# A change to a kernel

A Trainium2 kernel in raw Bass. Each change is traced through the code before it is run; then its result is given, and at the end why.

## The inputs

From the reference program:

~~~python
kernel_name = 'mk_conv_attn_hybrid_d4_conv_nhwc256_r4_a59cac'
~~~

The reference program's inputs, by name, type and shape:

~~~text
x: float32 [2, 16, 16, 64]
L0_conv_qkv_w: float32 [64, 192]
L0_conv_qkv_b: float32 [192]
L0_conv_rpb: float32 [8, 13, 13]
L0_conv_proj_w: float32 [64, 64]
L0_conv_proj_b: float32 [64]
L0_conv_g1_w: float32 [64, 16]
L0_conv_g1_b: float32 [16]
L0_conv_g2_w: float32 [16, 1]
L0_conv_g2_b: float32 [1]
L0_conv_ln_g: float32 [64]
L0_conv_ln_b: float32 [64]
L1_conv_gamma: float32 [64]
L1_conv_beta: float32 [64]
L1_conv_Wq: float32 [64, 64]
L1_conv_bq: float32 [64]
L1_conv_Wk: float32 [64, 64]
L1_conv_bk: float32 [64]
L1_conv_Wv: float32 [64, 64]
L1_conv_bv: float32 [64]
L1_conv_Wp: float32 [64, 64]
L1_conv_bp: float32 [64]
L2_attn_Wqkv: float32 [3, 64, 192]
L2_attn_Wproj: float32 [64, 64]
L2_attn_bproj: float32 [64]
L2_ffn_gate_w: float32 [64, 8]
L2_ffn_gate_b: float32 [8]
L2_ffn_W1: float32 [8, 64, 128]
L2_ffn_b1: float32 [8, 128]
L2_ffn_W2: float32 [8, 128, 64]
L2_ffn_b2: float32 [8, 64]
L3_attn_fc_w: float32 [64, 64]
L3_attn_fc_b: float32 [64]
L3_attn_score_w: float32 [64]
L3_ffn_U_i: float32 [64, 64]
L3_ffn_V_i: float32 [64, 64]
L3_ffn_b_i: float32 [64]
L3_ffn_U_f: float32 [64, 64]
L3_ffn_V_f: float32 [64, 64]
L3_ffn_b_f: float32 [64]
L3_ffn_U_c: float32 [64, 64]
L3_ffn_V_c: float32 [64, 64]
L3_ffn_b_c: float32 [64]
L3_ffn_U_o: float32 [64, 64]
L3_ffn_V_o: float32 [64, 64]
L3_ffn_b_o: float32 [64]
~~~

## The kernel

This version passes the check below. Parts that the changes do not touch are left out, as marked.

~~~python
from contextlib import ExitStack
import concourse.bass as bass
from concourse import mybir
F32 = mybir.dt.float32
BF16 = mybir.dt.bfloat16
F16 = mybir.dt.float16
U32 = mybir.dt.uint32
ALU = mybir.AluOpType
ACT = mybir.ActivationFunctionType
AX = mybir.AxisListType
P = 128
B, SIDE, C = 2, 16, 64
N = SIDE * SIDE
HALVES = N // P
HEADS, HD, K = 8, 8, 7
BAND = 11
KEYS = BAND * SIDE
KCH = KEYS // 2
KROW0 = (0, SIDE - BAND)
APAD, BPAD = 4, 9
AROWS, BCOLS = 2 * K - 1 + 2 * APAD, 2 * K - 1 + 2 * BPAD
E, HID = 8, 128
DIL = (1, 2, 3)
UP_FIRST = 5
PADT = 3
CHUNK = 8
LAST = 32
STEPS_IN_BODY = 2 * CHUNK
HSCALE = 256.0
VSCALE = 16.0
PRE = HSCALE * VSCALE
GRID = 8192.0
GATES = "gio"
WSCALE = 256.0
OUTSIDE = -1.0e30
WARM_UP = 9
CONST = dict(ident=P, centre=P, means=B)
LATER = dict(group=P, eighths=96, dup0=P, diff=P, iota=E, onehot=E * P)
W0 = dict(q=P, k=P, v=P, g1=32, g2=P, proj0=C, proj1=C)
W1 = dict(q=P, k=P, v=P, p=P)
W2 = {f"{n}{d}": P for d in range(3) for n in "qkv"} | dict(proj=P)
# ... lines 42 to 44 left out
VEC = ["bq0", "bk0", "bv0_0", "bv0_1", "bp0", "g1b", "g2b", "lng", "lnb", "gamma", "beta", "bq1", "bk1", "bv1", "bp1",
       "bp2", "fcb"] + [f"b1_{e}" for e in range(E)] + [f"b2_{e}" for e in range(E)]
VECS = {n: 1 for n in VEC} | dict(gateb=E, heads=HEADS // 2)
def width(columns):
    return sum(columns.values())
def cols(tile, columns, name):
    at = 0
    for n, w in columns.items():
        if n == name:
            return tile[:, at:at + w]
        at += w
    raise KeyError(name)
def build(nc, x, const, later, vec, positions, w0, w1, w2, w3, w4, w5, out):
    with ExitStack() as ctx:
        def sb(name, shape, dt=F32):
            return ctx.enter_context(nc.sbuf_tensor(name, shape, dt))
        semaphores = {}
        def on(name):
            if name not in semaphores:
                semaphores[name] = ctx.enter_context(nc.semaphore("s_" + name))
            return semaphores[name]
        banks = [ctx.enter_context(nc.psum_tensor(f"banks{i}", [P, 2, 512], F32)) for i in range(4)]
        bank = [banks[i // 2][:, i % 2] for i in range(8)]
        cst, ltr = sb("cst", [P, width(CONST)]), sb("ltr", [P, width(LATER)])
        vcs = sb("vcs", [P, width(VECS)])
        w0s, w1s, w2s = sb("w0s", [P, width(W0)]), sb("w1s", [P, width(W1)]), sb("w2s", [P, width(W2)])
        w3s, w4s, w5s = sb("w3s", [P, width(W3)]), sb("w4s", [P, width(W4)]), sb("w5s", [P, width(W5)])
        rel = sb("rel", [P, HEADS // 2, HALVES, 2, KEYS])
        def c(name):
            for tile, columns in ((cst, CONST), (ltr, LATER)):
                if name in columns:
                    return cols(tile, columns, name)
        def v(name):
            return cols(vcs, VECS, name)
        xf = sb("xf", [P, N])
        q0 = sb("q0", [P, N])
        km = sb("km", [P, HEADS // 2, N])
        k0 = sb("k0", [P, N])
        vch = sb("vch", [KCH, 2 * HALVES, B * HEADS, 32])
        g1 = sb("g1", [32, N])
        g2bh, bq0s = sb("g2bh", [P, 1]), sb("bq0s", [P, 1])
        gate = sb("gate", [P, N])
        gateh = sb("gateh", [P, N])
        sc = sb("sc", [P, 4, 2, KEYS])
        pr = sb("pr", [P, 5, 2, KEYS])
        nmx = sb("nmx", [P, 32])
        sums = sb("sums", [P, 32])
# ... lines 92 to 129 left out
        PARTS = B * 2 * E
# ... lines 131 to 153 left out
        ysum = sb("ysum", [P, N])
        stored = (slice(0, N - LAST), slice(N - LAST, N))
        ident = c("ident")
        norm_bank, var_bank = ({n: (bank[3 * (n == 5) + i], bank[3 * (n == 5) + i + 1]) for n in range(1, 6)} for i in (0, 2))
        half = [slice(h * P, (h + 1) * P) for h in range(HALVES)]
        up_to = [banks[k] for k in (0, 3, 2, 0, 3, 0, 3, 0)]
        up_after = [0, 0, 0, 1, 2, 4, 5, 6]
# ... lines 161 to 163 left out
        UNITS = [(b, qt, 2 * half + j) for half in range(2) for qt in range(HALVES) for b in range(B) for j in range(2)]
        NU = len(UNITS)
        PER_HALF = NU // 4
# ... lines 167 to 170 left out
        def _(sp):
            sp.dma_start(xf[:], x).then_inc(on("x_in"), 16)
            for pair in range(HEADS // 2):
                sp.dma_start(rel[:, pair], positions[:, pair]).then_inc(on("rel_in%d" % pair), 16)
                if pair == 0:
                    sp.dma_start(cst[:], const).then_inc(on("const_in"), 16)
            for w, name, dram in ((ltr, "later_in", later), (w1s, "w1_in", w1), (w2s, "w2_in", w2), (w3s, "w3_in", w3),
                                  (w5s, "w5_in", w5), (w4s, "w4_in", w4)):
                sp.dma_start(w[:], dram).then_inc(on(name), 16)
            for part, made in zip(stored, ("ysum_most", "ysum_last")):
                sp.wait_ge(on(made), 1)
                sp.dma_start(out[:, part], ysum[:, part]).then_inc(on("out"), 16)
            sp.wait_ge(on("out"), 16 * len(stored))
        @block.gpsimd
        def _(pool):
# ... lines 186 to 195 left out
            pool.tensor_copy(idb[:], ident).then_inc(on("idb_ready"), 1)
            pool.wait_ge(on("later_in"), 16)
            pool.tensor_copy(oneh[:], c("onehot")[0:PARTS]).then_inc(on("oneh_ready"), 1)
            pool.wait_ge(on("w5_in"), 16)
            vw = w5s[:, 3 * P:6 * P]
            flat = vparts[:].rearrange("p a g m -> p a (g m)")
            for part in (slice(0, 3 * P), slice(6 * P, 9 * P)):
                pool.tensor_scalar(w5s[:, part], w5s[:, part], PRE, None, ALU.mult).then_inc(on("ub_scaled"), 1)
            pool.tensor_scalar(vsc[:], vw, VSCALE, None, ALU.mult).then_inc(on("v_split"), 1)
            pool.wait_ge(on("v_split"), 1)
            pool.tensor_copy(flat[:, 0], vsc[:]).then_inc(on("v_split"), 1)
            pool.wait_ge(on("v_split"), 2)
            pool.tensor_tensor(vrest[:], vsc[:], flat[:, 0], ALU.subtract).then_inc(on("v_split"), 1)
            pool.wait_ge(on("v_split"), 3)
            pool.tensor_copy(flat[:, 1], vrest[:]).then_inc(on("v_parts"), 1)
            pool.wait_ge(on("t2"), HALVES)
            for e in range(E):
                pool.wait_ge(on("weighted"), e + 1 + (e == E - 1))
                if e:
                    pool.wait_ge(on("t3_part"), e)
                pool.tensor_tensor(t3part[:, e], t3part[:, e - 1] if e else t2[:], ye[:, e], ALU.add)\
                    .then_inc(on("t3_part"), 1)
            most = stored[0]
            pool.wait_ge(on("h_ready"), N - LAST)
            pool.wait_ge(on("t4"), HALVES)
            pool.tensor_tensor(ysum[:, most], hs[:, most], t4[:, most], ALU.add).then_inc(on("ysum_most"), 1)
        @block.scalar
        def _(act):
            asked = [0]
            def ask_table(function):
                asked[0] += 1
                act.activation(junk[:, asked[0]:asked[0] + 1], epsc[:, 0:1], function).then_inc(on("table"), 1)
            act.dma_start(w0s[:], w0).then_inc(on("w0_in"), 16)
            act.dma_start(vcs[:], vec).then_inc(on("vec_in"), 16)
            act.wait_ge(on("eps_set"), 1)
            ask_table(ACT.Tanh)
            act.wait_ge(on("q0_mm"), 1)
            act.wait_ge(on("bq0s"), 1)
            act.activation(q0[:], bank[0][:, 0:N], ACT.Identity, scale=HD ** -0.5,
                           bias=bq0s[:]).then_inc(on("q0"), 1)
            act.wait_ge(on("g1_mm"), 1)
            act.wait_ge(on("vec_in"), 16)
            act.activation(g1[:], bank[7][0:32, N:2 * N], ACT.Relu, bias=v("g1b")[0:32]).then_inc(on("g1_ready"), 1)
            def numerators(u):
                act.wait_ge(on("neg_max"), 2 * u + 2)
                if u >= 5:
                    act.wait_ge(on("p_turned"), u - 4)
                for h in range(2):
                    k = 2 * u + h
                    act.activation(pr[:, u % 5, h], sc[:, u % 4, h], ACT.Exp, bias=nmx[:, k:k + 1], scale=-1.0,
                                   accum_out=sums[:, k:k + 1]).then_inc(on("p_ready"), 1)
            def turned_copy(u):
                act.wait_ge(on("p_turned"), u + 1)
                if u >= 4 and u % 2 == 0:
                    act.wait_ge(on("pv_mm"), u // 2 - 1)
                act.activation(pt[:, u % 4].rearrange("p a c -> p (a c)"), bank[4 + u % 2][0:KCH, :], ACT.Copy)\
                   .then_inc(on("pt_ready"), 1)
            for u in range(NU + 3):
                if u < NU:
                    numerators(u)
                if u == 1:
                    act.wait_ge(on("v0_mm"), 4)
                    act.wait_ge(on("vch_zero"), 1)
                    act.activation(vch[:, :, :, 0:HD].rearrange("p a h d -> p (a h) d"),
                                   bank[6][0:KCH, :].rearrange("p (a d) -> p a d", d=HD), ACT.Copy)\
                       .then_inc(on("vch"), 1)
                if u == 2:
                    act.wait_ge(on("g2_mm"), 1)
                    act.wait_ge(on("g2bh"), 1)
                    act.activation(gateh[:], bank[7][:, 0:N], ACT.Tanh, bias=g2bh[:], scale=0.5)\
                       .then_inc(on("gateh"), 1)
                if u >= 3:
                    turned_copy(u - 3)
            act.wait_ge(on("pv_mm"), NU // 2)
            act.activation(of[:, 1], bank[7][:], ACT.Identity, bias=v("bv0_1")).then_inc(on("of1"), 1)
            def root(n):
                ask_table(ACT.Sqrt)
                first = HALVES * (n - 1)
                for h in range(HALVES):
                    if n == 5:
                        break
                    act.wait_ge(on("dif_mm"), first + h + 1)
                    act.activation(sq[:, half[h]], norm_bank[n][h][:, 0:P], ACT.Square).then_inc(on("squares"), 1)
                act.wait_ge(on("eps_set"), 2)
                for h in range(HALVES):
                    act.wait_ge(on("var_mm"), first + h + 1)
                    act.activation(sd[:, h], var_bank[n][h][:, 0:B], ACT.Sqrt, bias=epsc[:, 0:1]).then_inc(on("root"), 1)
            root(1)
            act.wait_ge(on("gvar"), 1)
            act.activation(gtm[:, 2:3], gtm[:, 1:2], ACT.Sqrt, scale=-1.0, bias=epsc[:, 1:2]).then_inc(on("gsd"), 1)
            ask_table(ACT.Exp)
            act.wait_ge(on("k1_mm"), 1)
            act.activation(k1[:], bank[1][:, 0:N], ACT.Identity, bias=v("bk1")).then_inc(on("k1"), 1)
            act.wait_ge(on("v1_mm"), 1)
            act.activation(v1[:].rearrange("p a c -> p (a c)"), bank[6][:, 0:N], ACT.Copy).then_inc(on("v1"), 1)
            for u in range(4):
                act.wait_ge(on("neg_max1"), u + 1)
                act.activation(p1[:, u], bank[2 + u][:, 0:N], ACT.Exp, bias=nm1[:, u:u + 1], scale=-1.0,
                               accum_out=sm1[:, u:u + 1]).then_inc(on("p1_ready"), 1)
            act.wait_ge(on("p1_turned"), 4)
# ... lines 296 to 313 left out
            def gelu(e):
                act.wait_ge(on("up_mm"), e + 1)
                act.activation(hg[:, e].rearrange("p (b n) -> p b n", b=B), up_to[e][:, :, 0:N], ACT.Gelu,
                               bias=v(f"b1_{e}")).then_inc(on("gelu"), 1)
            for e in range(E):
                gelu(e)
            root(4)
            ask_table(ACT.Sigmoid)
            for h in range(HALVES):
                act.wait_ge(on("fc_mm"), h + 1)
                act.activation(qt4[:, half[h]], bank[4 + h][:, 0:P], ACT.Tanh, bias=v("fcb")).then_inc(on("qt4"), 1)
            for h in range(HALVES):
                act.wait_ge(on("score_mm"), h + 1)
                act.activation(wsig[:, half[h]], bank[4 + h][:, 0:P], ACT.Sigmoid).then_inc(on("wsig"), 1)
            root(5)
            ask_table(ACT.Sigmoid)
            with act.Fori(0, N, STEPS_IN_BODY) as base:
                for u in range(STEPS_IN_BODY):
                    t, pre, at, two = base + u, (u // CHUNK) * 3, u % CHUNK, u % 2
                    act.wait_ge(on("i_pre"), t + 1)
                    act.wait_ge(on("cell_ready"), t + 1)
                    act.activation(gi[:], bank[pre + 1][:, at:at + 1], ACT.Sigmoid, scale=1.0 / PRE)
                    act.wait_ge(on("g_pre"), t + 1)
                    act.activation(gt, bank[pre][:, at:at + 1], ACT.Tanh, scale=1.0 / PRE)\
                       .then_inc(on("gates"), 1)
                    act.wait_ge(on("o_pre"), t + 1)
                    act.activation(go[:, two, 0:3], bank[pre + 2][:, at:at + 1].broadcast_to([P, 3]), ACT.Sigmoid,
                                   scale=1.0 / PRE).then_inc(on("o_gate"), 1)
                    if u == 0:
                        act.wait_ge(on("grid_set"), 2)
                    act.wait_ge(on("gates"), t + 1)
                    act.wait_ge(on("hc_ready"), t + 1)
                    act.activation(tc_ends, gt.broadcast_to([P, 2]), ACT.Tanh, scale=gi[:],
                                   bias=hc[:]).then_inc(on("tanh_c"), 1)
        @block.tensor
        def _(pe):
            mm = pe.matmul
            def keep_clock(free_bank, n):
                for _ in range(n):
                    mm(free_bank[:], blank[:, 0:P], blank[:], start=True, stop=True, skip_group_check=True)
            pe.wait_ge(on("blank_set"), 1)
            keep_clock(bank[1], WARM_UP)
            pe.wait_ge(on("x_in"), 16)
            pe.wait_ge(on("w0_in"), 16)
            mm(bank[5][:, 0:N], cols(w0s, W0, "k"), xf[:], start=True, stop=True).then_inc(on("k0_mm"), 1)
            mm(bank[0][:, 0:N], cols(w0s, W0, "q"), xf[:], start=True, stop=True).then_inc(on("q0_mm"), 1)
            mm(bank[7][0:32, N:2 * N], cols(w0s, W0, "g1"), xf[:], start=True, stop=True).then_inc(on("g1_mm"), 1)
            def inputs_of_values():
                for qt in range(HALVES):
                    for ch in range(2):
                        at = KROW0[qt] * SIDE + ch * KCH
                        mm(bank[6][0:KCH, (2 * qt + ch) * P:(2 * qt + ch + 1) * P], xf[:, at:at + KCH],
                           cols(w0s, W0, "v"), start=True, stop=True).then_inc(on("v0_mm"), 1)
                pe.wait_ge(on("g1_ready"), 1)
                mm(bank[7][:, 0:N], cols(w0s, W0, "g2")[0:32], g1[:], start=True, stop=True).then_inc(on("g2_mm"), 1)
            ROWS = P // 4
            def scores(s):
                b, qt, first = UNITS[2 * s]
                at = KROW0[qt] * SIDE
                if s >= 2:
                    pe.wait_ge(on("neg_max"), 4 * (s - 1))
                if s >= 2:
                    keep_clock(bank[2 * (s % 2)], 2)
                for j in range(2):
                    if s % PER_HALF == 0:
                        pe.wait_ge(on("km"), first + j + 1)
                    for h in range(2):
                        r = slice((2 * b + h) * ROWS, (2 * b + h + 1) * ROWS)
                        m = mm(bank[2 * (s % 2) + h][:, j * KEYS:(j + 1) * KEYS], q0[r, qt * P:(qt + 1) * P],
                               km[r, first + j, at:at + KEYS], start=True, stop=True)
                m.then_inc(on("s_mm"), 1)
            def turn(u):
                pe.wait_ge(on("normalised"), u + 1)
                if u >= 2:
                    pe.wait_ge(on("pt_ready"), u - 1)
                if u == 1:
                    pe.wait_ge(on("k0"), 1)
                for h in range(2):
                    for ch in range(2):
                        m = pe.transpose(bank[4 + u % 2][0:KCH, (2 * h + ch) * P:(2 * h + ch + 1) * P],
                                         pr[:, u % 5, h, ch * KCH:(ch + 1) * KCH], ident)
                m.then_inc(on("p_turned"), 1)
            def values(s):
                pe.wait_ge(on("pt_ready"), 2 * s + 2)
                if s == 0:
                    pe.wait_ge(on("vch"), 1)
                for ch in range(2):
                    for u in (2 * s, 2 * s + 1):
                        b, qt, pair = UNITS[u]
                        g, j = divmod(pair, 2)
                        for h in range(2):
                            row = 32 * (2 * j + h)
                            m = mm(bank[6 + g][row:row + 32, (b * HALVES + qt) * P:(b * HALVES + qt + 1) * P],
                                   vch[:, 2 * qt + ch, b * HEADS + HEADS // 2 * h + pair], pt[:, u % 4, 2 * h + ch],
                                   start=(ch == 0), stop=(ch == 1), skip_group_check=True)
                m.then_inc(on("pv_mm"), 1)
            pe.wait_ge(on("q0"), 1)
            for u in range(NU + 4):
                if u < NU and u % 2 == 0:
                    scores(u // 2)
                if u == 0:
                    inputs_of_values()
                if 3 <= u < NU + 3:
                    turn(u - 3)
                if u == 6:
                    pe.wait_ge(on("gateh"), 1)
                if u >= 6 and u % 2 == 0:
                    values(u // 2 - 3)
            values(NU // 2 - 1)
            keep_clock(bank[4], 3)
            for g in range(2):
                pe.wait_ge(on(f"of{g}"), 1)
                for b in range(B):
                    m = mm(bank[1][b * C:(b + 1) * C, 0:N], cols(w0s, W0, f"proj{g}"), of[:, g, b * N:(b + 1) * N],
                           start=(g == 0), stop=(g == 1), skip_group_check=True)
            m.then_inc(on("proj0_mm"), 1)
            keep_clock(bank[4], 3)
            def b_part(parity, k):
                return mm(bank[3 * parity + k][:, 0:CHUNK], w5s[:, (6 + k) * P:(7 + k) * P], ones[:],
                          start=True, stop=False, skip_group_check=True)
            def norm(n, src=None, made=None):
                first = HALVES * (n - 1)
                if made:
                    for h in range(HALVES):
                        pe.wait_ge(on(made), h + 1)
                        mm(norm_bank[n][h][:, 0:P], c("centre"), src[:, half[h]], start=True, stop=True)\
                            .then_inc(on("dif_mm"), 1)
                if n == 5:
# ... lines 442 to 464 left out
            pe.wait_ge(on("w1_in"), 16)
            mm(bank[0][:, 0:N], cols(w1s, W1, "q"), xn[:], start=True, stop=True).then_inc(on("q1_mm"), 1)
            mm(bank[1][:, 0:N], cols(w1s, W1, "k"), xn[:], start=True, stop=True).then_inc(on("k1_mm"), 1)
            for h in range(HALVES):
                m = mm(bank[6][:, h * P:(h + 1) * P], xn[:, h * P:(h + 1) * P], cols(w1s, W1, "v"),
                       start=True, stop=True)
            m.then_inc(on("v1_mm"), 1)
            pe.wait_ge(on("k1"), 1)
            pe.wait_ge(on("q1"), 1)
            for u in range(4):
                b, qt = u // 2, u % 2
                r = slice(b * C, (b + 1) * C)
                mm(bank[2 + u][:, 0:N], q1[r, qt * P:(qt + 1) * P], k1[r, :], start=True, stop=True)\
                    .then_inc(on("s1_mm"), 1)
            keep_clock(bank[1], 5)
            for u in range(4):
                b, qt = u // 2, u % 2
                pe.wait_ge(on("p1_ready"), u + 1)
                for ch in range(HALVES):
                    m = pe.transpose((bank[7] if b == 0 else bank[0])[:, ch * N + qt * P:ch * N + (qt + 1) * P],
                                     p1[:, u, ch * P:(ch + 1) * P], ident)
                m.then_inc(on("p1_turned"), 1)
            mm(bank[2][:, 0:N], cols(w1s, W1, "p"), v("bv1").broadcast_to([P, N]), start=True, stop=False)
            for b in range(B):
                pe.wait_ge(on("rm1"), b + 1)
                for qt in range(HALVES):
                    m = mm(bank[3][b * C:(b + 1) * C, qt * P:(qt + 1) * P],
                           rm1[:, 2 * b + qt:2 * b + qt + 1].broadcast_to([P, C]), ident, start=True, stop=True)
            m.then_inc(on("rm1_mm"), 1)
            pe.wait_ge(on("v1"), 1)
# ... lines 495 to 501 left out
            pe.wait_ge(on("o1"), 1)
            mm(bank[2][:, 0:N], cols(w1s, W1, "p"), o1[:], start=False, stop=True).then_inc(on("proj1_mm"), 1)
            keep_clock(bank[6], 2)
            norm(2, t1, "t1")
            pe.wait_ge(on("x2"), HALVES)
            pe.wait_ge(on("w2_in"), 16)
            for d in range(3):
                mm(bank[d][:, 0:N], cols(w2s, W2, f"k{d}"), x2[:], start=True, stop=True).then_inc(on("qkv2_mm"), 1)
                mm(bank[3 + d][:, 0:N], cols(w2s, W2, f"q{d}"), x2[:], start=True, stop=True).then_inc(on("qkv2_mm"), 1)
            def values_in(d):
                mm(v2_bank[d][:, 0:N], cols(w2s, W2, f"v{d}"), x2[:], start=True, stop=True).then_inc(on("qkv2_mm"), 1)
            pe.wait_ge(on("k2_ready"), 2)
            for n in range(9):
# ... lines 515 to 527 left out
            def proj_sum(d, start=False, stop=False):
                pe.wait_ge(on("wa"), d + 1)
                return mm(bank[6][:, 0:N], cols(w2s, W2, "proj"), wa[:, d], start=start, stop=stop)
            def proj_last(d):
                pe.wait_ge(on("wv"), 3 * d + 3)
                mm(bank[6][:, 0:N], cols(w2s, W2, "proj"), wv[:, d, 2], start=False, stop=False)
            for n in range(9):
                d, j = divmod(n, 3)
# ... lines 536 to 553 left out
            norm(3, t2, "t2")
            mm(bank[2][:, 0:4 * E], ident, v("gateb")[:, None, :].broadcast_to([P, 4, E]), start=True, stop=False,
               skip_group_check=True)
            pe.wait_ge(on("w3_in"), 16)
            for h in range(HALVES):
                pe.wait_ge(on("x3"), h + 1)
                m = mm(bank[2][:, h * B * E:(h + 1) * B * E], x3[:, half[h]], cols(w3s, W3, "gate"), start=False, stop=True,
                       skip_group_check=True)
            m.then_inc(on("gate_mm"), 1)
            def up(e):
                if up_after[e]:
                    pe.wait_ge(on("gelu"), up_after[e])
                for b in range(B):
                    r = slice(b * C, (b + 1) * C)
                    m = mm(up_to[e][:, b, 0:N], cols(w3s, W3, "up")[r, e * HID:(e + 1) * HID], x3[r, :],
                           start=True, stop=True)
                m.then_inc(on("up_mm"), 1)
            def spread_weights(k):
                if k >= 1:
                    pe.wait_ge(on("spread"), k)
                for e in (2 * k, 2 * k + 1):
                    m = mm(spread_bank[:, e % 2 * N:(e % 2 + 1) * N], oneh[:, e * P:(e + 1) * P], cwt[:],
                           start=True, stop=True)
                m.then_inc(on("cw_mm"), 1)
            def down(e):
                pe.wait_ge(on("gelu"), e + 1)
                for b in range(B):
                    m = mm(down_to[e][b * C:(b + 1) * C], cols(w3s, W3, "down")[:, e * C:(e + 1) * C],
                           hg[:, e, b * N:(b + 1) * N], start=True, stop=True, skip_group_check=True)
                m.then_inc(on("down_mm"), 1)
# ... lines 584 to 625 left out
            for h in range(HALVES):
                pe.wait_ge(on("x4"), h + 1)
                mm(bank[4 + h][:, 0:P], cols(w4s, W4, "fc"), x4[:, half[h]], start=True, stop=True).then_inc(on("fc_mm"), 1)
            for h in range(HALVES):
                mm(bank[6 + h][:, 0:P], c("dup0"), x4[:, half[h]], start=True, stop=True)
# ... lines 631 to 640 left out
            def x_part(parity, k, start):
                return mm(bank[3 * parity + k][:, 0:CHUNK], w5s[:, k * P:(k + 1) * P], x5[:, bass.ds(start, CHUNK)],
                          start=False, stop=False, skip_group_check=True)
            def recur(parity, k, at, part, h):
                return mm(bank[3 * parity + k][:, at:at + 1], vparts[:, part, k], h, start=False, stop=False,
                          skip_group_check=True)
            pe.wait_ge(on("x5"), 1)
            pe.wait_ge(on("v_parts"), 1)
            for k in (1, 0, 2):
                x_part(0, k, 0)
            pe.wait_ge(on("x5"), HALVES)
            with pe.Fori(0, N, STEPS_IN_BODY) as base:
                for u in range(STEPS_IN_BODY):
                    t, parity, at = base + u, u // CHUNK, u % CHUNK
                    pe.wait_ge(on("ha_ready"), t + 1)
                    for k, part in ((1, 0), (1, 1), (0, 0)):
                        recur(parity, k, at, part, ha[:])
                    pe.wait_ge(on("hb_ready"), t + 1)
                    recur(parity, 1, at, 0, hb[:]).then_inc(on("i_pre"), 1)
                    recur(parity, 0, at, 1, ha[:])
                    recur(parity, 0, at, 0, hb[:]).then_inc(on("g_pre"), 1)
                    for part in range(2):
                        recur(parity, 2, at, part, ha[:])
                    recur(parity, 2, at, 0, hb[:]).then_inc(on("o_pre"), 1)
                    if at < 3:
                        b_part(1 - parity, at)
                    elif at < 6:
                        x_part(1 - parity, at - 3, base + (parity + 1) * CHUNK)
        @block.vector
        def _(dve):
            tt, ts, stt = dve.tensor_tensor, dve.tensor_scalar, dve.scalar_tensor_tensor
            links = [0]
            def link(ins):
                links[0] += 1
                ins.then_inc(on("dve_link"), 1)
                dve.wait_ge(on("dve_link"), links[0])
            dve.wait_ge(on("x_in"), 16)
            dve.wait_ge(on("vec_in"), 16)
            ts(bq0s[:], v("bq0"), HD ** -0.5, None, ALU.mult).then_inc(on("bq0s"), 1)
            ts(g2bh[:], v("g2b"), 0.5, None, ALU.mult).then_inc(on("g2bh"), 1)
            def masked_k(h):
                head = cols(vcs, VECS, "heads")[:, h:h + 1]
                if h < 2:
                    m = ts(km[:, h], bank[5][:, 0:N], v("bk0"), head, ALU.add, ALU.mult)
                else:
                    m = ts(km[:, h], k0[:], head, None, ALU.mult)
                m.then_inc(on("km"), 1)
            dve.wait_ge(on("k0_mm"), 1)
            for h in range(2):
                masked_k(h)
            ts(k0[:], bank[5][:, 0:N], v("bk0"), None, ALU.add).then_inc(on("k0"), 1)
            def row_min(u):
                b, qt, pair = UNITS[u]
                if u % 2 == 0:
                    dve.wait_ge(on("s_mm"), u // 2 + 1)
                if u in (0, 1, NU // 2, NU // 2 + 1):
                    dve.wait_ge(on("rel_in%d" % pair), 16)
                if u >= 4:
                    dve.wait_ge(on("p_ready"), 2 * (u - 3))
                for h in range(2):
                    k = 2 * u + h
                    dve.tensor_tensor_reduce(sc[:, u % 4, h], bank[u // 2 % 2 * 2 + h][:, u % 2 * KEYS:(u % 2 + 1) * KEYS],
                                             rel[:, pair, qt, h], -1.0, 3.0e38, ALU.add, ALU.min,
                                             nmx[:, k:k + 1]).then_inc(on("neg_max"), 1)
            def normalise(u):
                k = 2 * u
                dve.wait_ge(on("p_ready"), k + 2)
                link(dve.reciprocal(rsum[:, k:k + 2], sums[:, k:k + 2]))
                for h in range(2):
                    m = ts(pr[:, u % 5, h], pr[:, u % 5, h], rsum[:, k + h:k + h + 1], None, ALU.mult)
                m.then_inc(on("normalised"), 1)
            for u in range(NU + 1):
                if u < NU:
                    row_min(u)
                if u >= 1:
                    normalise(u - 1)
                if u in (2, 4):
                    if u == 2:
                        dve.wait_ge(on("k0"), 1)
                    masked_k(2 + u // 4)
                if u == NU - 2:
                    dve.wait_ge(on("pv_mm"), NU // 4)
                    ts(of[:, 0], bank[6][:], v("bv0_0"), None, ALU.add).then_inc(on("of0"), 1)
            dve.wait_ge(on("gateh"), 1)
            ts(gate[:], gateh[:], 0.5, 0.5, ALU.mult, ALU.add).then_inc(on("gate"), 1)
            dve.wait_ge(on("proj0_mm"), 1)
            dve.wait_ge(on("gate"), 1)
            for h in half:
                link(stt(out=pg[:, h], in0=bank[1][:, h], scalar=v("bp0"), in1=gate[:, h], op0=ALU.add, op1=ALU.mult))
                tt(y0[:, h], pg[:, h], xf[:, h], ALU.add).then_inc(on("y0"), 1)
            def norm(n, dst, done):
                first = HALVES * (n - 1)
                for h in range(HALVES):
                    dve.wait_ge(on("dif_mm" if n == 5 else "squares"), first + h + 1)
                    dve.tensor_copy(dif[:, half[h]], norm_bank[n][h][:, 0:P]).then_inc(on("dif"), 1)
                    if n == 5:
                        dve.wait_ge(on("dif"), first + h + 1)
                        tt(sq[:, half[h]], dif[:, half[h]], dif[:, half[h]], ALU.mult).then_inc(on("squares"), 1)
                for h in range(HALVES):
                    dve.wait_ge(on("root"), first + h + 1)
                    dve.reciprocal(rs[:, h], sd[:, h]).then_inc(on("rs"), 1)
                for h in range(HALVES):
                    dve.wait_ge(on("rs_mm"), first + h + 1)
                    dve.wait_ge(on("dif"), first + h + 1)
                    tt(dst[:, half[h]], dif[:, half[h]], norm_bank[n][h][:, 0:P], ALU.mult).then_inc(on(done), 1)
            norm(1, lno, "lno")
            dve.wait_ge(on("lno"), HALVES)
            link(dve.bn_stats(st6[:], lno[:]))
            link(dve.bn_aggr(st2[:], st6[:]))
            ts(gst[:, 0:1], st2[:, 0:1], v("lng"), v("lnb"), ALU.mult, ALU.add).then_inc(on("gst_mean"), 1)
            ts(st2[:, 1:2], st2[:, 1:2], v("lng"), v("lng"), ALU.mult, ALU.mult).then_inc(on("gst_mean"), 1)
            dve.wait_ge(on("gst_mean"), 2)
            stt(out=gst[:, 1:2], in0=gst[:, 0:1], scalar=gst[:, 0:1], in1=st2[:, 1:2], op0=ALU.mult, op1=ALU.add)\
                .then_inc(on("gst"), 1)
            tt(gtm[:, 0:1], v("gamma"), v("lng"), ALU.mult).then_inc(on("gst_mean"), 1)
# ... lines 756 to 764 left out
            tt(gtm[:, 4:5], gtm[:, 3:4], gtm[:, 0:1], ALU.mult).then_inc(on("gst_mean"), 1)
            link(stt(out=gtm[:, 7:8], in0=gtm[:, 3:4], scalar=gtm[:, 5:6], in1=v("beta"), op0=ALU.mult, op1=ALU.add))
            dve.wait_ge(on("gst_mean"), 5)
            ts(xn[:], lno[:], gtm[:, 4:5], gtm[:, 7:8], ALU.mult, ALU.add).then_inc(on("xn"), 1)
            dve.wait_ge(on("q1_mm"), 1)
            ts(q1[:], bank[0][:, 0:N], v("bq1"), -(C ** -0.5), ALU.add, ALU.mult).then_inc(on("q1"), 1)
            for u in range(4):
                dve.wait_ge(on("s1_mm"), u + 1)
# ... lines 773 to 783 left out
            for h in half:
                stt(out=t1[:, h], in0=bank[2][:, h], scalar=v("bp1"), in1=xn[:, h], op0=ALU.add, op1=ALU.add)\
                    .then_inc(on("t1"), 1)
            norm(2, x2, "x2")
# ... lines 788 to 797 left out
            link(dve.tensor_reduce(lmx[:], logits.rearrange("p h j x -> p h x j"), AX.X, ALU.max))
            tt(le[:], logits, lmx[:][:, :, None, :].broadcast_to([P, HALVES, 3, 3 * B]), ALU.subtract)\
                .then_inc(on("shifted"), 1)
            dve.wait_ge(on("e2_ready"), 1)
            link(dve.tensor_reduce(lsum[:], le2[:].rearrange("p h j x -> p h x j"), AX.X, ALU.add))
            link(dve.reciprocal(lrec[:], lsum[:]))
            for d in range(3):
                x = slice(d * B, (d + 1) * B)
                tt(lw[:, d].rearrange("p j (h b) -> p h j b", h=HALVES), le2[:, :, :, x],
                   lrec[:, :, None, x].broadcast_to([P, HALVES, 3, B]), ALU.mult).then_inc(on("lw"), 1)
            for d in range(3):
                dve.wait_ge(on("lw"), d + 1)
                ts(wb[:, d].rearrange("p j h (b c) -> p (j h b) c", b=B),
                   lw[:, d].rearrange("p j x -> p (j x)")[:, :, None].broadcast_to([P, 3 * HALVES * B, C]),
                   1.0 / len(DIL), None, ALU.mult).then_inc(on("wb"), 1)
            def weighted_value(n):
                d, j = divmod(n, 3)
                s = PADT + (j - 1) * DIL[d]
                dve.wait_ge(on("w_turned"), n + 1)
                dve.wait_ge(on("v2_ready"), d + 1)
                tt(wv[:, d, j], bank[2 + n % 4][:, 0:N], vp[:, d, s:s + N], ALU.mult).then_inc(on("wv"), 1)
            def sum_two(d):
                dve.wait_ge(on("wv"), 3 * d + 2)
                tt(wa[:, d], wv[:, d, 0], wv[:, d, 1], ALU.add).then_inc(on("wa"), 1)
            for n in range(9):
                weighted_value(n)
# ... lines 824 to 826 left out
            for h in half:
                stt(out=t2[:, h], in0=bank[6][:, h], scalar=v("bp2"), in1=t1[:, h], op0=ALU.add, op1=ALU.add)\
                    .then_inc(on("t2"), 1)
            norm(3, x3, "x3")
            dve.wait_ge(on("gate_mm"), 1)
            lg = bank[2][:, 0:4 * E].rearrange("p (u e) -> p u e", e=E)
            link(dve.tensor_reduce(mg[:], lg, AX.X, ALU.max))
            tt(lg2[:], lg, mg[:][:, :, None].broadcast_to([P, 4, E]), ALU.subtract).then_inc(on("lg2"), 1)
            dve.wait_ge(on("lg2"), 1)
            for u in range(4):
# ... lines 837 to 842 left out
            dve.wait_ge(on("eg"), 1)
            link(dve.tensor_reduce(sg[:], eg[:], AX.X, ALU.add))
            link(dve.reciprocal(rg[:], sg[:]))
            link(tt(pg3[:], eg[:], rg[:][:, :, None].broadcast_to([P, 4, E]), ALU.mult))
            for k in range(2):
                m = tt(picked[:, k], c("iota")[:, None, :].broadcast_to([P, 4, E]),
                       topf[:, k][:, :, None].broadcast_to([P, 4, E]), ALU.is_equal)
            link(m)
            link(tt(mask[:], picked[:, 0], picked[:, 1], ALU.add))
            link(stt(out=cw[:], in0=mask[:], scalar=WSCALE, in1=pg3[:], op0=ALU.mult, op1=ALU.mult))
            with nc.allow_low_precision(reason="two parts of 11 bits each hold a weight to single precision"):
# ... lines 854 to 858 left out
            def spread_copy(k):
                dve.wait_ge(on("cw_mm"), k + 1)
                dve.tensor_copy(spread[:, 2 * k:2 * k + 2].rearrange("p e n -> p (e n)"), spread_bank[:])\
                   .then_inc(on("spread"), 1)
            spread_copy(0)
            for e in range(E):
                if e % 2 == 0:
                    if e // 2 + 1 < E // 2:
                        spread_copy(e // 2 + 1)
                    dve.wait_ge(on("spread"), e // 2 + 1)
                dve.wait_ge(on("down_mm"), e + 2 if e in (0, 2, 4) else e + 1)
                for h in half if e == E - 1 else (slice(0, N),):
                    stt(out=ye[:, e, h], in0=down_to[e][:, h], scalar=v(f"b2_{e}"), in1=spread[:, e, h], op0=ALU.add,
                        op1=ALU.mult).then_inc(on("weighted"), 1)
            t3 = t3part[:, E - 1]
            norm(4, x4, "x4")
            dve.wait_ge(on("w4_in"), 16)
            tt(sdf[:], cols(w4s, W4, "s1"), cols(w4s, W4, "s0"), ALU.subtract).then_inc(on("sdf"), 1)
            dve.wait_ge(on("t3_part"), E)
            for h in range(HALVES):
                at = half[h]
                dve.wait_ge(on("dup_mm"), h + 1)
                tt(cc2[:, at], bank[6 + h][:, 0:P], t3[:, at], ALU.add).then_inc(on("cc2"), 1)
                dve.wait_ge(on("wsig"), h + 1)
                tt(cc[:, at], bank[6 + h][:, P:2 * P], wsig[:, at], ALU.mult).then_inc(on("cc"), 1)
                dve.wait_ge(on("cc"), h + 1)
                dve.wait_ge(on("cc2"), h + 1)
                tt(t4[:, at], cc[:, at], cc2[:, at], ALU.add).then_inc(on("t4"), 1)
            dve.memset(tq[:, 1:2], GRID).then_inc(on("grid_set"), 1)
            dve.memset(tq[:, 2:3], -GRID).then_inc(on("grid_set"), 1)
# ... lines 889 to 895 left out
            with dve.Fori(0, N, STEPS_IN_BODY) as base, nc.allow_low_precision(reason=split):
                for u in range(STEPS_IN_BODY):
                    t, two = base + u, u % 2
                    o = go[:, two, 0:1]
                    dve.wait_ge(on("o_gate"), t + 1)
                    ts(go[:, two, 3:4], o, -1.0, None, ALU.mult).then_inc(on("minus_o"), 1)
                    dve.wait_ge(on("tanh_c"), t + 1)
                    dve.tensor_tensor_reduce(terms_a[:, two], tq[:, 0:3], go[:, two, 0:3], HSCALE, 0.0,
                                             ALU.mult, ALU.add, ha[:]).then_inc(on("ha_ready"), 1)
                    dve.wait_ge(on("minus_o"), t + 1)
                    dve.tensor_tensor_reduce(terms_b[:, two], tq, go[:, two], -HSCALE, 0.0,
                                             ALU.mult, ALU.add, hb[:]).then_inc(on("hb_ready"), 1)
                    stt(out=cell[:], in0=gt, scalar=gi[:], in1=hc[:], op0=ALU.mult, op1=ALU.add)\
                        .then_inc(on("cell_ready"), 1)
                    tt(hs[:, bass.ds(t, 1)], tc, o, ALU.mult).then_inc(on("h_ready"), 1)
# ... lines 911 to 913 left out
            dve.wait_ge(on("h_ready"), N)
            tt(ysum[:, last], hs[:, last], t4[:, last], ALU.add).then_inc(on("ysum_last"), 1)
def constants(np):
    f = np.float32
# ... lines 918 to 928 left out
    src, dst = np.arange(P)[:, None], np.arange(P)[None, :]
    out["dup0"] = ((src < C) & (dst % C == src)).astype(f)
    out["diff"] = (dst >= C) * ((src == dst).astype(f) - (src == dst - C).astype(f))
    out["iota"] = np.tile(np.arange(E), (P, 1))
# ... lines 933 to 939 left out
def kernel(**inputs):
# ... lines 941 to 944 left out
    def blocks(w):
        k, m = w.shape
        out = np.zeros((2 * k, 2 * m), w.dtype)
        out[:k, :m] = w
        out[k:, m:] = w
        return out
    def rows(w):
        return np.concatenate([w, np.zeros((P - w.shape[0], w.shape[1]), w.dtype)])
    def blocks(w):
        none = np.zeros(w.shape, w.dtype)
        return np.concatenate([np.concatenate([w, none], axis=1), np.concatenate([none, w], axis=1)])
    def both(x):
        return rows(np.tile(x.reshape(-1, 1), (2, 1)))
    def spread(x, half):
        heads = [2 * half + j + HEADS // 2 * h for j in range(2) for h in range(2)]
        x = x.reshape(HEADS, HD, -1)[heads]
        return np.pad(x, ((0, 0), (0, 32 - HD), (0, 0))).reshape(P, -1)
    def pack(columns, parts):
        return np.ascontiguousarray(np.concatenate([parts[n] for n in columns], axis=1))
# ... lines 964 to 967 left out
    s = np.tile(a["L3_attn_score_w"].reshape(C, 1), (1, C))
    qkv = L0["qkv_w"]
    wqkv = a["L2_attn_Wqkv"]
    parts = {
        "w0": pack(W0, dict(q=blocks(qkv[:, :C]), k=blocks(qkv[:, C:2 * C]), v=blocks(qkv[:, 2 * C:]),
                            g1=blocks(L0["g1_w"]), g2=rows(blocks(np.tile(L0["g2_w"], (1, C)))),
# ... lines 974 to 977 left out
        "w3": pack(W3, dict(gate=blocks(a["L2_ffn_gate_w"]),
                            up=np.tile(a["L2_ffn_W1"].transpose(1, 0, 2).reshape(C, E * HID), (2, 1)),
# ... lines 980 to 984 left out
    parts["w5"] = pack(W5, {f"U{g}": blocks(F3[f"U_{n}"]) for g, n in lstm.items()}
                       | {f"V{g}": blocks(F3[f"V_{n}"]) for g, n in lstm.items()}
                       | {f"b{g}": rows(np.tile(F3[f"b_{n}"].reshape(1, C), (1, 2))) for g, n in lstm.items()})
    qb = L0["qkv_b"]
# ... lines 989 to 994 left out
    vec["gateb"] = np.tile(a["L2_ffn_gate_b"].reshape(1, E), (P, 1))
# ... lines 996 to 1013 left out
    args = [nc.dram_tensor(f"in_{n}", parts[n].shape, mybir.dt.from_np(parts[n].dtype), kind="ExternalInput").ap()
            for n in order]
    args.append(nc.dram_tensor("out_y", (P, N), F32, kind="ExternalOutput").ap())
# ... lines 1017 to 1020 left out
~~~

## The check

Each version is built for the chip and then run in the instruction-level simulator with its race detector on. The run must end, and the outputs must be finite and agree with the reference within bounds. A version can fail by a data race, a semaphore race, a deadlock, NaN or inf, wrong values, a read of memory that it has not written, or a refusal by the build. The simulator fills memory that was never written with NaN and refuses most reads of bytes that still belong to an earlier tile. The race detector takes semaphore waits and drains, with what follows from them, as order. Queue order serves between TensorE's matmuls and transposes, except in the row-tile case below; on another engine it does not order a compute instruction's write after an earlier compute instruction's read, whatever the distance. It also counts as data races, when nothing orders them, two engines on one PSUM bank and 32-partition quadrant, reads included; two matmuls from different row tiles of one tiling mode into one bank and quadrant; and two Pool instructions in which different Q7 cores both read or both write the same 16 partitions, the cores being counted from each operand's start partition. A wait on an engine's compute instruction covers its earlier compute instructions. Most reads of SBUF or PSUM bytes last written under another tensor's name are refused, padding included.

## Change 1, to the kernel above

~~~diff
--- before.py
+++ after.py
@@ -229,10 +229,11 @@
             act.dma_start(vcs[:], vec).then_inc(on("vec_in"), 16)
             act.wait_ge(on("eps_set"), 1)
             ask_table(ACT.Tanh)
-            act.wait_ge(on("q0_mm"), 1)
-            act.wait_ge(on("bq0s"), 1)
-            act.activation(q0[:], bank[0][:, 0:N], ACT.Identity, scale=HD ** -0.5,
-                           bias=bq0s[:]).then_inc(on("q0"), 1)
+            for qt, qb in enumerate((bank[0], bank[4])):
+                act.wait_ge(on("q0_mm"), qt + 1)
+                act.wait_ge(on("bq0s"), 1)
+                act.activation(q0[:, qt * P:(qt + 1) * P], qb[:, qt * P:(qt + 1) * P], ACT.Identity, scale=HD ** -0.5,
+                               bias=bq0s[:]).then_inc(on("q0"), 1)
             act.wait_ge(on("g1_mm"), 1)
             act.wait_ge(on("vec_in"), 16)
             act.activation(g1[:], bank[7][0:32, N:2 * N], ACT.Relu, bias=v("g1b")[0:32]).then_inc(on("g1_ready"), 1)
@@ -355,10 +356,12 @@
             keep_clock(bank[1], WARM_UP)
             pe.wait_ge(on("x_in"), 16)
             pe.wait_ge(on("w0_in"), 16)
-            mm(bank[5][:, 0:N], cols(w0s, W0, "k"), xf[:], start=True, stop=True).then_inc(on("k0_mm"), 1)
-            mm(bank[0][:, 0:N], cols(w0s, W0, "q"), xf[:], start=True, stop=True).then_inc(on("q0_mm"), 1)
-            mm(bank[7][0:32, N:2 * N], cols(w0s, W0, "g1"), xf[:], start=True, stop=True).then_inc(on("g1_mm"), 1)
+            for kb, qb, keys, queries in ((bank[5], bank[0], slice(0, KEYS), slice(0, P)),
+                                          (bank[3], bank[4], slice(KEYS, N), slice(P, N))):
+                mm(kb[:, keys], cols(w0s, W0, "k"), xf[:, keys], start=True, stop=True).then_inc(on("k0_mm"), 1)
+                mm(qb[:, queries], cols(w0s, W0, "q"), xf[:, queries], start=True, stop=True).then_inc(on("q0_mm"), 1)
             def inputs_of_values():
+                mm(bank[7][0:32, N:2 * N], cols(w0s, W0, "g1"), xf[:], start=True, stop=True).then_inc(on("g1_mm"), 1)
                 for qt in range(HALVES):
                     for ch in range(2):
                         at = KROW0[qt] * SIDE + ch * KCH
@@ -372,10 +375,16 @@
                 at = KROW0[qt] * SIDE
                 if s >= 2:
                     pe.wait_ge(on("neg_max"), 4 * (s - 1))
+                if s == 1:
+                    pe.wait_ge(on("km"), 2)
+                if s == 2:
+                    pe.wait_ge(on("q0"), 2)
                 if s >= 2:
                     keep_clock(bank[2 * (s % 2)], 2)
                 for j in range(2):
-                    if s % PER_HALF == 0:
+                    if s == 0:
+                        pe.wait_ge(on("km_near"), j + 1)
+                    if s % PER_HALF == 0 and s:
                         pe.wait_ge(on("km"), first + j + 1)
                     for h in range(2):
                         r = slice((2 * b + h) * ROWS, (2 * b + h + 1) * ROWS)
@@ -386,6 +395,8 @@
                 pe.wait_ge(on("normalised"), u + 1)
                 if u >= 2:
                     pe.wait_ge(on("pt_ready"), u - 1)
+                if u == 0:
+                    pe.wait_ge(on("q0"), 2)
                 if u == 1:
                     pe.wait_ge(on("k0"), 1)
                 for h in range(2):
@@ -678,17 +689,21 @@
             dve.wait_ge(on("vec_in"), 16)
             ts(bq0s[:], v("bq0"), HD ** -0.5, None, ALU.mult).then_inc(on("bq0s"), 1)
             ts(g2bh[:], v("g2b"), 0.5, None, ALU.mult).then_inc(on("g2bh"), 1)
+            near, far = slice(0, KEYS), slice(KEYS, N)
             def masked_k(h):
                 head = cols(vcs, VECS, "heads")[:, h:h + 1]
-                if h < 2:
-                    m = ts(km[:, h], bank[5][:, 0:N], v("bk0"), head, ALU.add, ALU.mult)
-                else:
-                    m = ts(km[:, h], k0[:], head, None, ALU.mult)
-                m.then_inc(on("km"), 1)
+                ts(km[:, h], k0[:], head, None, ALU.mult).then_inc(on("km"), 1)
+            def first_masked_k(h, keys, src, made):
+                head = cols(vcs, VECS, "heads")[:, h:h + 1]
+                ts(km[:, h, keys], src[:, keys], v("bk0"), head, ALU.add, ALU.mult).then_inc(on(made), 1)
             dve.wait_ge(on("k0_mm"), 1)
             for h in range(2):
-                masked_k(h)
-            ts(k0[:], bank[5][:, 0:N], v("bk0"), None, ALU.add).then_inc(on("k0"), 1)
+                first_masked_k(h, near, bank[5], "km_near")
+            ts(k0[:, near], bank[5][:, near], v("bk0"), None, ALU.add).then_inc(on("k0"), 1)
+            dve.wait_ge(on("k0_mm"), 2)
+            ts(k0[:, far], bank[3][:, far], v("bk0"), None, ALU.add).then_inc(on("k0"), 1)
+            for h in range(2):
+                first_masked_k(h, far, bank[3], "km")
             def row_min(u):
                 b, qt, pair = UNITS[u]
                 if u % 2 == 0:
@@ -716,7 +731,7 @@
                     normalise(u - 1)
                 if u in (2, 4):
                     if u == 2:
-                        dve.wait_ge(on("k0"), 1)
+                        dve.wait_ge(on("k0"), 2)
                     masked_k(2 + u // 4)
                 if u == NU - 2:
                     dve.wait_ge(on("pv_mm"), NU // 4)
~~~

### Trace

1. Hunks, in order.
- ACT: one q0 activation becomes two halves, from bank[0] columns 0:128 and bank[4] columns 128:256. It waits on q0_mm 1 and 2, and q0 counts to 2.
- PE: the k and q matmuls are split. Keys 0:176 go to bank[5] and 176:256 to bank[3]; queries go to bank[0] and bank[4]. The g1 matmul moves into `inputs_of_values`.
- PE `scores`: new waits are km 2 at s==1, q0 2 at s==2 and km_near j+1 at s==0. The km wait stays only for nonzero s divisible by PER_HALF.
- PE `turn`: q0 2 at u==0.
- DVE: km and k0 are built near (0:176), then far (176:256). The semaphore km_near is new, and k0 counts to 2.
- DVE: the wait before `masked_k(2)` becomes k0 2.

2. Constants. KEYS = 11*16 = 176, KCH = 88, KROW0 = (0, 5), N = 256. NU = 16 and PER_HALF = 4. Score steps: s=0 is b 0, qt 0, first 0; s=1 is b 1, qt 0; s=2 is b 0, qt 1; s=3 is b 1, qt 1; s=4 starts first = 2 with b 0, qt 0.

3. Does ACT read only written PSUM? PE issues k near (k0_mm 1), q low (q0_mm 1), k far (k0_mm 2), q high (q0_mm 2). ACT reads `qb[:, qt * P:(qt + 1) * P]`: bank[0] 0:128 after q0_mm 1, bank[4] 128:256 after q0_mm 2. These are the written columns. The bias bq0s is waited in both trips. The operands are fp32 PSUM in and SBUF out, legal on ScalarE. One matmul output is at most 176 fp32, inside a bank.

4. Do early readers collide with PE's next writes? While ACT reads bank 0, PE writes banks 3 and 4, then stops at `pe.wait_ge(on("q0"), 1)` before scores(0) writes banks 0 and 1. While DVE reads bank 5, PE writes banks 0, 3, 4, 1, 6 and 7. Bank 4 and bank 5 share the tensor `banks[2]`, yet they are separate 2 KiB banks, and collisions go by bank and quadrant.

5. Does scores(0) read written operands? It reads q0[r, 0:128], finished by q0 1, and km[r, 0 or 1, 0:176]. DVE writes these ranges in `first_masked_k(h, near, bank[5], "km_near")`, and the j-th wait is km_near j+1. The near slice is exactly 176 columns, so no far column is touched. Covered.

6. Bank 3: DVE reads columns 176:256 three times after k0_mm 2: k0 far, then km far for h=0 and h=1. scores(1) writes bank[2] and bank[3]. Its new wait `pe.wait_ge(on("km"), 2)` is met by the last of the three reads, and a wait on that instruction covers the earlier ones. This stands before the matmuls, so overwriting bank 3 is ordered.

7. scores(1) operands: q0[64:128, 0:128] under q0 1 and km near under km_near 2, both waited already by PE.

8. scores(2) reads q0[0:64, 128:256] and km columns 80:256, which cross near and far. q0 2 is waited at s==2; km 2 was waited at s==1. The near halves precede it on DVE and were waited by km_near 2. scores(3) inherits all of it.

9. Count for the second half: far writes give km 1 and 2, `masked_k(2)` gives 3, `masked_k(3)` gives 4. At s=4 the waits are first + j + 1 = 3 and 4. The numbers agree. All increments of km are by DVE in sequence, so none can stand in for another.

10. k0: near increments to 1 and far to 2. `masked_k(2)` reads all 256 columns of k0 after `dve.wait_ge(on("k0"), 2)`; masked_k(3) follows the same wait. Both halves are in SBUF by then. km rows 2 and 3 are written whole.

11. Bank 5 reuse: turn(1) writes bank[5] after k0 1. The bank 5 readers are km near h=0, h=1 and k0 near; the last one raises k0 to 1. No later instruction reads the old bank 5 contents, because the far ones use bank[3]. So value 1 suffices although the final count is 2.

12. Bank 4 reuse: turn(0) transposes into bank[4][0:88]. ACT reads the high queries there, and `pe.wait_ge(on("q0"), 2)` at u==0 stands before the transposes. turn(2) and later inherit it.

13. Banks 6 and 7: g1 is now issued after scores(0), before the value matmuls. ACT waits g1_mm 1, reads bank[7][0:32, 256:512], and raises g1_ready; PE waits for it before g2 writes bank 7. The value matmuls go to bank 6 meanwhile. The g1 read is a full-row matmul and g2 a 32-row one, with a semaphore between. Nothing else writes bank 7 in between.

14. Row tiles: bank 0 first takes full-row matmuls, then scores with rows 0:32; bank 3 takes k far, then rows 96:128 of scores(1). The semaphore chains through ACT and DVE separate them. The pairing of h with bank is not altered. Every new matmul starts and stops its own group, and no open group shares banks 3 or 4, so first_mm clearing harms no partial sum.

15. Is there a cycle? PE needs q0 1 and km_near 2; ACT needs q0_mm 1 and bq0s; DVE needs k0_mm 1. All come earlier. ACT then needs q0_mm 2, issued before PE's first q0 wait, and g1_mm, issued after scores(0). PE waits g1_ready, which needs g1_mm and vec_in. scores(1) needs km 2, whose DVE instructions need k0_mm 2 and precede row_min(0). turn(0) needs normalised 1, from ACT numerators(0) and neg_max 2, which need s_mm 1. All flow forward.

16. Values: column splits of a matmul leave each product alone; scale, bias and mask are as before. Left-out lines 92 to 129, 161 to 163 and 167 to 170 could name k0 or bank 4, but the printed phase shows all their uses here; no verdict rests on them.

17. Weighing: no fault was found. The riskiest new access is the far key projection in bank 3, overwritten by scores(1), closed by `pe.wait_ge(on("km"), 2)`. Next is bank 4, closed by the q0 2 wait in turn(0). The forecast is that the version passes.

Verdict before the run: it passes the check (chance of passing: 94 in 100).

### Result

The version passed the check.

## Why change 1 passed

A near version failed with a data race:

~~~text
PsumBankConflict: PSUM bank conflict (core 0): PE WRITE(banks1) and the earlier DVE READ(banks1) both use PSUM bank 3, partitions 0-31, and nothing orders them: the earlier instruction is DVE instruction #8 and engine PE is only synchronized with DVE instructions through #6.
[cut]
~~~

From that version to this one:

~~~diff
--- before.py
+++ after.py
@@ -377,7 +377,6 @@
                     pe.wait_ge(on("neg_max"), 4 * (s - 1))
                 if s == 1:
-                    pe.wait_ge(on("k0"), 2)
+                    pe.wait_ge(on("km"), 2)
                 if s == 2:
-                    pe.wait_ge(on("km"), 2)
                     pe.wait_ge(on("q0"), 2)
                 if s >= 2:
~~~

The riskiest place is bank 3. The change puts the far keys there with `mm(kb[:, keys], ...)`, and DVE reads columns 176:256 three times: once for `k0[:, far]`, then in `first_masked_k(h, far, bank[3], "km")` for h = 0 and 1. `scores(1)` overwrites bank 3 with its h = 1 products, on all 128 partitions.

The line that keeps it right is `pe.wait_ge(on("km"), 2)` under `if s == 1`. The last reader makes the second `km` increment, and by the check's text a wait on an engine's compute instruction covers its earlier compute instructions.

The near version waited there for `k0` 2 and left `km` 2 to s == 2. Counting DVE instructions from `bq0s` as #1, `k0[:, far]` is #6 and the two far `km` writes are #7 and #8. The message says that PE is synchronized through #6 and that the earlier reader is #8. It does not name the PE instruction; the first one to write bank 3 after that wait is in `scores(1)`.

The deciding rule is in the check and the message: two engines on one bank and quadrant need an order, reads included. The Trainium skill's page "PSUM — Partial Sum Buffer" says the same of the chip, where an overlap raises `PSUM_COLLISION`. The printed wait supplies the order on the chip as well, by the code; the chip was not run.

The trace in hindsight. The forecast was right. Step 6 decided it: it counted three DVE reads of bank 3 and closed them with `km` 2, the wait that the near version lacked at s == 1. Step 8 rightly lets `scores(2)` inherit that wait. The result settles for the simulator the doubts on bank 3, bank 5 and the far columns of `km`. Step 16 mentions left-out lines, but the forecast does not rest on them.

To carry over. When a projection is split so that its second part lies in a bank that a later matmul overwrites, find the last reader of that bank and check that semaphore waits or drains, with what follows from them, order the overwriting engine after that reader, as a wait on that reader's semaphore does, and not only after an earlier reader of the same bank.
